# A change to a kernel

A Trainium2 kernel in raw Bass. Each change is traced through the code before it is run; then its result is given, and at the end why.

## The inputs

From the reference program:

~~~python
kernel_name = 'mk_xattn_ffn_d1_seqx_r8_f9c058'
~~~

The reference program's inputs, by name, type and shape:

~~~text
x: float32 [16, 56, 128]
ctx_1024: float32 [16, 1500, 128]
mask_BxSxS2_bf1: bool [16, 56, 1500]
L0_xattn_Wq: float32 [16, 128, 64]
L0_xattn_Wk: float32 [16, 128, 64]
L0_xattn_Wv: float32 [16, 128, 64]
L0_xattn_Wo: float32 [1024, 128]
L0_ffn_ln1_w: float32 [128]
L0_ffn_ln2_w: float32 [128]
L0_ffn_wq: float32 [128, 128]
L0_ffn_wk: float32 [128, 64]
L0_ffn_wv: float32 [128, 64]
L0_ffn_wo: float32 [128, 128]
L0_ffn_router_w: float32 [128, 8]
L0_ffn_w_gate: float32 [8, 128, 448]
L0_ffn_w_up: float32 [8, 128, 448]
L0_ffn_w_down: float32 [8, 448, 128]
~~~

## The kernel

This version passes the check below. Parts that the changes do not touch are left out, as marked.

~~~python
from contextlib import ExitStack
import concourse.bass as bass
from concourse import mybir
ALU = mybir.AluOpType
ACT = mybir.ActivationFunctionType
AX_X = mybir.AxisListType.X
F32 = mybir.dt.float32
F32R = mybir.dt.float32r
BF16 = mybir.dt.bfloat16
I32 = mybir.dt.int32
U8 = mybir.dt.uint8
B, SQ, D = 16, 56, 128
SK = 1500
H, DH = 16, 64
KT = 125
NT = SK // KT
HALF = H // 2 * SQ
COLS = H * SQ
UNITS = 2 * NT
SUMS = UNITS - 2
# ... lines 21 to 23 left out
DUOS, WIDE = E // 2, 2 * M
MT = 128
NM = WIDE // MT
STEPS = DUOS * 2 * NM
SPREAD_AT = (0, M // MT, M // MT + 1)
SPREADS = len(SPREAD_AT)
# ... lines 30 to 37 left out
NP = 6
LAG = 4
PAIRS = B // 2
ROW2 = 64
ROWS = ROW2 + SQ
CH = 500
NCH = SK // CH
HP = H // 2
MAXES = HP * NCH
# ... lines 47 to 53 stand in the diff
RSQRT_SEED, NEWTON_STEPS = 0x5F3759DF, 3
GSETS = 6
FOLD_AT, DEN_AT, PROJECT_AT, TURN_AT = (1, 2, 3, 4), 8, (9, 11, 12, 14, 16, 17, 19, 21), 21
TURN_ROWS_AT, QK_AT = 17, (19, 20, 21, 22)
QK_BANKS = (5, 6, 7, 4)
HEADS_FOLD = 4
HEADS_OUT = 2
def xattn_ffn_kernel(nc: bass.Bass, t, out):
    ctx, cross, attention = ExitStack(), ExitStack(), ExitStack()
    with ctx:
        def kept(name, shape, dtype=F32):
            return ctx.enter_context(nc.sbuf_tensor(name, shape, dtype))
        def sb(name, shape, dtype=F32):
            return cross.enter_context(nc.sbuf_tensor(name, shape, dtype))
        def own(name, shape, dtype=F32):
            return attention.enter_context(nc.sbuf_tensor(name, shape, dtype))
        def sem(name):
            return ctx.enter_context(nc.semaphore(name))
# ... lines 72 to 81 left out
        v_sel = kept("v_sel", [2 * SQ, D])
        w_left = sb("w_left", [2 * DH, H, D])
        w_right = sb("w_right", [2 * DH, H, D])
        wq, wv, wk, wo = w_left[0:DH], w_left[DH:2 * DH], w_right[0:DH], w_right[DH:2 * DH]
        a_w = sb("a_w", [D, H, D])
        row_sel = sb("row_sel", [ROW2, COLS])
        pair_sel = sb("pair_sel", [ROW2 + HP, HP, 2 * SQ])
        xn = sb("xn", [128, PAIRS, D])
        xnT = sb("xnT", [128, PAIRS, D])
# ... lines 91 to 97 stand in the diff
        max_part = sb("max_part", [2 * SQ, HP, NCH])
        max_all = sb("max_all", [2 * SQ, HP])
        def by_batch(i):
# ... lines 101 to 113 stand in the diff
        y_rows = sb("y_rows", [128, D])
        cross.close()
        z = kept("z", [128, PAIRS, D])
        zn = kept("zn", [128, PAIRS, D])
        hT = kept("hT", [D, PAIRS * 128])
        rank_tri = kept("rank_tri", [128, E, E])
        up_raw = kept("up_raw", [D, 2, WIDE])
        down_raw = kept("down_raw", [MT, NM, D])
        expert_sel_f = kept("expert_sel_f", [LOW + E, DUOS, SPREADS, MT])
        hT_twice = own("hT_twice", [D, B, 2 * SQ])
        turn_a, turn_b = own("turn_a", [D, 512]), own("turn_b", [D, 512])
        qT, kT = own("qT", [D, PAIRS * 128]), own("kT", [D, PAIRS * 128])
        causal_f = own("causal_f", [SQ, COLS])
        causal = own("causal", [SQ, COLS], BF16)
        ident_b = own("ident_b", [SQ, ROWS], BF16)
        v_heads = own("v_heads", [2 * SQ, B, HA // 2, 2 * DA + 2])
# ... lines 130 to 143 left out
        gate_cols = [kept(f"gate_cols{i}", [MT, HALF]) for i in range(2)]
        silu = [kept(f"silu{i}", [MT, HALF]) for i in range(NA)]
        act_raw = [kept(f"act_raw{i}", [MT, HALF]) for i in range(NA)]
        act_f = [kept(f"act_f{i}", [MT, HALF]) for i in range(NA)]
        act_hi = [kept(f"act_hi{i}", [MT, HALF], F32R) for i in range(NA)]
        act_lo = [kept(f"act_lo{i}", [MT, HALF], F32R) for i in range(NA)]
# ... lines 150 to 155 left out
        def bank(name):
            return ctx.enter_context(nc.psum_tensor(name, [128, 512], F32))
        scores = [bank(f"scores{i}") for i in range(2)]
# ... lines 159 to 162 left out
        s_wqk, s_wvo, s_const = sem("s_wqk"), sem("s_wvo"), sem("s_const")
        s_set = sem("s_set")
        s_step = sem("s_step")
        s_v_ones = sem("s_v_ones")
        s_clear = sem("s_clear")
        s_square = sem("s_square")
        s_gset = sem("s_gset")
        s_shset = sem("s_shset")
        s_fold = sem("s_fold")
# ... lines 172 to 186 stand in the diff
        s_y, s_y_add = sem("s_y"), sem("s_y_add")
        s_out = sem("s_out")
        s_small, s_mixed = sem("s_small"), sem("s_mixed")
        s_cast, s_twice = sem("s_cast"), sem("s_twice")
        s_zn, s_hT, s_hT_sb = sem("s_zn"), sem("s_hT"), sem("s_hT_sb")
        s_qk, s_rope, s_v, s_v_sb = sem("s_qk"), sem("s_rope"), sem("s_v"), sem("s_v_sb")
        s_kh, s_att, s_att_sub, s_att_exp = sem("s_kh"), sem("s_att"), sem("s_att_sub"), sem("s_att_exp")
        s_attT, s_attT_sb, s_ao, s_ao_sb = sem("s_attT"), sem("s_attT_sb"), sem("s_ao"), sem("s_ao_sb")
        s_aoT, s_aoT_sb, s_wo, s_z = sem("s_aoT"), sem("s_aoT_sb"), sem("s_wo"), sem("s_z")
# ... lines 196 to 213 left out
        block = ctx.enter_context(nc.Block())
        @block.sync
        def _(sp):
            sp.wait_ge(s_set, 1)
            for half in range(2):
                sp.dma_start(x_rows[ROW2 * half:ROW2 * half + SQ, :, :],
                             t["x"].rearrange("(t two) q d -> two q t d", two=2)[half]).then_inc(s_x, 16)
            for w, name in ((wq, "wqT"), (wk, "wkT")):
                sp.dma_start(w, t[name]).then_inc(s_wqk, 16)
            for c, name in ((ident, "ident"), (row_sel, "row_sel")):
                sp.dma_start(c[:], t[name]).then_inc(s_const, 16)
            sp.dma_start(pair_sel[ROW2:ROW2 + HP], t["pair_sel"]).then_inc(s_const, 16)
            def load(b):
# ... lines 227 to 233 stand in the diff
            sp.wait_ge(s_bias_k, NCH)
            for n, w in attn_w.items():
                sp.dma_start(w[:], t[f"attn_{n}"]).then_inc(s_small, 16)
# ... lines 237 to 250 stand in the diff
            for e in range(DUOS):
                if e:
                    sp.wait_ge(*low_parts(e - 1, 3))
                sp.dma_start(up_raw[:], t["w_up"][e]).then_inc(s_up_raw, 16)
                sp.dma_start(down_raw[:], t["w_down"][e]).then_inc(s_down_raw, 16)
            for c in range(2):
                sp.wait_ge(s_final, c + 1)
                for half in range(2):
                    sp.dma_start(out.rearrange("(t two) q d -> two q t d", two=2)[half][:, 4 * c:4 * c + 4],
                                 z[ROW2 * half:ROW2 * half + SQ, 4 * c:4 * c + 4, :]).then_inc(s_out, 16)
            sp.wait_ge(s_out, 64)
        @block.tensor
        def _(pe):
            banks = scores + outT
# ... lines 265 to 273 left out
            def fold_queries(pair, g):
                if g == 0:
                    pe.wait_ge(s_xq, pair + 1)
                elif g > 1:
                    pe.wait_ge(s_q_lo, 6 * pair + g - 1)
# ... lines 279 to 282 left out
            def max_scores(b, q, d, first=False):
                c, r = d // HP, d % HP
                if first and r == 0:
                    pe.wait_ge(s_kT_hi, c + 1)
                if q == 0 and d in (0, 2, 4, 6):
                    pe.wait_ge(s_q_hi, 3 * b + 1 + d // 2)
                elif q == 1 and d in (0, 4):
                    pe.wait_ge(s_q_hi, 3 * (b - 1) + 5 + d // 4)
                if not (first and d < 2):
                    pe.wait_ge(s_max_used, MAXES * b + d - 1)
                nc.tensor.matmul(maxs[d % 2][0:2 * SQ, 0:CH], q_hi[q][:, r * 2 * SQ:(r + 1) * 2 * SQ],
                                 kT_hi[q][:, c * CH:(c + 1) * CH], start=True, stop=True).then_inc(s_max, 1)
# ... lines 295 to 298 left out
            def score(b, q, u, first):
                ks, cs, out_ = slice(u // 2 * KT, u // 2 * KT + KT), slice(u % 2 * HALF, u % 2 * HALF + HALF), \
                    scores[u % 2][0:KT, 0:HALF]
                if first and u == 0:
                    pe.wait_ge(s_kT_lo, NCH)
                    pe.wait_ge(s_q_lo, 4)
                    pe.wait_ge(s_bias_k, NCH)
                if not (first and u < 2):
                    pe.wait_ge(s_p, UNITS * b + u - 1)
                nc.tensor.matmul(out_, kT_hi[q][:, ks], q_hi[q][:, cs], start=True, stop=False)
                nc.tensor.matmul(out_, kT_hi[q][:, ks], q_lo[q][:, cs], start=False, stop=False)
                nc.tensor.matmul(out_, kT_lo[q][:, ks], q_hi[q][:, cs], start=False, stop=False)
                if u < 2:
                    pe.wait_ge(s_shift, 2 * b + u + 1)
                nc.tensor.matmul(out_, bias_k[q][:, ks], shift[q][:, cs], start=False, stop=True).then_inc(s_scores, 1)
# ... lines 314 to 327 stand in the diff
                for h in range(H):
                    mm = nc.tensor.matmul(misc[1][ROW2 * q:ROW2 * q + SQ, h:h + 1], sums[q][:, h * SQ:(h + 1) * SQ],
                                          ones[0:KT, 0:1], start=True, stop=True)
                mm.then_inc(s_den, 1)
            def project(pair, g):
                if g == 1:
                    pe.wait_ge(s_inv, 2 * pair + 2)
                elif g > 1:
                    pe.wait_ge(s_y_add, H * pair + HEADS_OUT * (g - 1))
                for k in range(HEADS_OUT):
                    h = HEADS_OUT * g + k
                    mm = nc.tensor.matmul(misc[g % 2][0:ROWS, k * D:(k + 1) * D], o_pair[:, h, 0:ROWS], b_w[:, h, :],
                                          start=True, stop=True)
                mm.then_inc(s_y, 1)
            def step(b, q, pair=0, first=False, last=False):
                for u in range(UNITS):
                    chunks = [] if last else MAX_AT[q][u]
                    score(b, q, u, first)
                    for d in chunks[:-1]:
                        max_scores(b + 1, 1 - q, d)
                    if u >= LAG:
                        weigh(b, q, u - LAG, first)
                    elif not first:
                        weigh(b - 1, 1 - q, UNITS - LAG + u, False)
                    if not last:
                        if u in FOLD_AT and q == 1:
                            fold_queries(pair + 1, FOLD_AT.index(u))
                        for d in chunks[-1:]:
                            max_scores(b + 1, 1 - q, d)
                    if u == DEN_AT and not first:
                        denominators(b - 1, 1 - q)
                    if u in PROJECT_AT and q == 0 and not first:
                        project(pair, PROJECT_AT.index(u))
                    if u == TURN_AT and not last:
                        turn_maxima(b + 1)
                    if u == TURN_ROWS_AT and last:
                        turn_rows(0, s_zn, s_hT)
                    if u in QK_AT and last:
                        query_key(0, QK_AT.index(u))
            bank = scores + outT + maxs + misc
            def turn_rows(c, done, sem_):
                for i in range(4 * c, 4 * c + 4):
                    pe.wait_ge(done, i + 1)
# ... lines 371 to 392 left out
            for g in range(H // HEADS_FOLD):
# ... lines 394 to 402 left out
            with pe.Fori(0, PAIRS - 1) as i:
                step(2 * i + 1, 1, pair=i)
                step(2 * i + 2, 0, pair=i)
            step(B - 1, 1, last=True)
            for u in range(UNITS - LAG, UNITS):
                weigh(B - 1, 1, u, False)
            def batch(tile, b):
                return tile[:, ROW2 * b:ROW2 * b + SQ]
            def values(c):
# ... lines 412 to 419 left out
            def attend(i):
                if i < 2:
                    pe.wait_ge((s_p, s_o)[i], (UNITS * B, 2 * B)[i])
# ... lines 423 to 425 left out
                for c in range(2):
                    nc.tensor.matmul(bank[2 * (i % 2) + c][0:ROWS, 0:HALF], ident_b[:],
                                     causal[:, c * HALF:(c + 1) * HALF], start=True, stop=False)
                for h in range(2):
                    b = 2 * i + h
                    pe.wait_ge(s_kh, b + 1)
                    for c in range(2):
                        mm = nc.tensor.matmul(bank[2 * (i % 2) + c][ROW2 * h:ROW2 * h + SQ, 0:HALF], batch(qT, b),
# ... lines 434 to 453 left out
            def turn_output(i):
                pe.wait_ge(s_ao_sb, i + 1)
                if 0 < i < PAIRS - 1:
                    pe.wait_ge(s_z, i)
                nc.tensor.transpose(bank[out_banks(i)[1]][:, 0:ROWS], ao[i % 2][0:ROWS, :], ident[0:ROWS, 0:ROWS]) \
                    .then_inc(s_aoT, 1)
            def project_output(i):
                pe.wait_ge(s_aoT_sb, i + 1)
                nc.tensor.matmul(bank[out_banks(i)[2]][0:ROWS, 128:256], aoT[i % 2][:], attn_w["o"][:],
                                 start=True, stop=True).then_inc(s_wo, 1)
            pe.wait_ge(s_rope, 6)
            denominators(B - 1, 1)
            pe.wait_ge(s_o, 2 * B)
            for g in range(H // HEADS_OUT):
                if g == 4:
                    attend(0)
                project(PAIRS - 1, g)
            for i in range(PAIRS + 1):
                if i == 1:
                    attend(1)
                    pe.wait_ge(s_y_add, H * PAIRS)
                    values(0)
                    turn_rows(1, s_zn, s_hT)
                    for k in range(4):
                        query_key(1, k)
                    values(1)
# ... lines 480 to 501 left out
            def columns(tile, half):
                return tile[:, half * 512:half * 512 + 512].rearrange("p (b n) -> p b n", n=ROW2)[:, :, 0:SQ]
            def spread_gates(w):
                e, half = w // (2 * SPREADS), w // SPREADS % 2
# ... lines 506 to 509 left out
                o = bank[6 + w % 2][0:MT, 0:HALF]
                nc.tensor.matmul(o, expert_sel[:, e, w % SPREADS, :], columns(gateT, half), start=True, stop=True) \
                    .then_inc(s_gc, 1)
            def hidden(n):
                e, half, m = n // (2 * NM), n // NM % 2, n % NM
                ms = slice(MT * m, MT * m + MT)
                if n % (2 * NM) == 0:
                    pe.wait_ge(*low_parts(e, 2))
                if n in (0, NM):
                    pe.wait_ge(s_h_lo, half + 1)
                if m in SPREAD_AT and n:
                    spread_gates(spread_of(n))
                for k, (sem_, used) in enumerate(((s_gate, s_silu), (s_up, s_act_raw))):
                    if n >= 2:
                        pe.wait_ge(used, n - 1)
                    o = bank[2 * k + n % 2][0:MT, 0:HALF]
                    nc.tensor.matmul(o, up_hi[e % 2][:, k, ms], columns(h_hi, half), start=True, stop=False)
                    nc.tensor.matmul(o, up_hi[e % 2][:, k, ms], columns(h_lo, half), start=False, stop=False)
                    nc.tensor.matmul(o, up_lo[e % 2][:, k, ms], columns(h_hi, half), start=False, stop=True) \
                        .then_inc(sem_, 1)
            def down(n):
                e, half, m = n // (2 * NM), n // NM % 2, n % NM
                pe.wait_ge(*low_parts(e, 3))
                pe.wait_ge(s_act_lo, n + 1)
                o = bank[4 + half][:, 0:HALF]
                first, last = e == 0 and m == 0, e == DUOS - 1 and m == NM - 1
                nc.tensor.matmul(o, down_hi[e % 2][:, m, :], act_hi[n % NA][:], start=first, stop=False)
                nc.tensor.matmul(o, down_hi[e % 2][:, m, :], act_lo[n % NA][:], start=False, stop=False)
                nc.tensor.matmul(o, down_lo[e % 2][:, m, :], act_hi[n % NA][:], start=False, stop=last) \
# ... lines 539 to 564 left out
            turn_back(1)
        @block.scalar
        def _(act):
            banks = scores + outT
            def take_weights(which, g):
                act.wait_ge(s_fold, len(banks) * which + g + 1)
                nc.scalar.copy((a_w, b_w)[which][:, HEADS_FOLD * g:HEADS_FOLD * (g + 1), :], banks[g][:]) \
                    .then_inc(s_folded, 1)
            def split_keys(b, q, c):
# ... lines 574 to 584 stand in the diff
                nc.scalar.activation(bias_rows[:, c * CH:(c + 1) * CH], raw_mask[:, c * CH:(c + 1) * CH], ACT.Copy,
                                     bias=-BIG, scale=BIG).then_inc(s_bias_rows, 1)
            def mask_keys(b, q, c, first=False):
                if first and c == 0:
                    act.wait_ge(s_gset, GSETS)
                nc.scalar.activation(bias_k[q][0:SQ, c * CH:(c + 1) * CH], raw_mask[0:SQ, c * CH:(c + 1) * CH],
                                     ACT.Copy, bias=-BIG, scale=BIG).then_inc(s_bias_k, 1)
            def take_queries(pair, g):
                act.wait_ge(s_q, 4 * pair + g + 1)
                hs = slice(HEADS_FOLD * SQ * g, HEADS_FOLD * SQ * (g + 1))
                folded = misc[g % 2][:, 0:HEADS_FOLD * ROWS].rearrange("p (h n) -> p h n", h=HEADS_FOLD)
                nc.scalar.copy(q_hi[0][:, hs].rearrange("p (h n) -> p h n", n=SQ), folded[:, :, 0:SQ]).then_inc(s_q_hi, 1)
                nc.scalar.copy(q_next[:, hs].rearrange("p (h n) -> p h n", n=SQ), folded[:, :, ROW2:ROWS]) \
                    .then_inc(s_q_next, 1)
            def take_next_queries(half):
                hs = slice(half * HALF, (half + 1) * HALF)
# ... lines 601 to 607 stand in the diff
                nc.scalar.activation(p[u % NP][:], scores[u % 2][0:KT, 0:HALF], ACT.Exp, scale=SCALE).then_inc(s_p, 1)
            def take_output(b, q, half):
                act.wait_ge(s_pv, UNITS * b + UNITS - 1 + half)
                nc.scalar.copy(o_pair[:, HP * half:HP * (half + 1), ROW2 * q:ROW2 * q + SQ],
                               outT[half][:, 0:HALF].rearrange("p (h n) -> p h n", h=HP)).then_inc(s_o, 1)
            def step(b, q, pair=0, first=False, last=False):
                n = 1 - q
                for u in range(UNITS):
# ... lines 616 to 618 left out
                    if last:
                        continue
                    if u in (0, 5, 7):
                        split_keys(b + 1, n, (0, 5, 7).index(u))
                    if u in (2, 3, 4, 5) and q == 1:
                        take_queries(pair + 1, u - 2)
                    if u in (3, 4) and q == 0:
                        take_next_queries(u - 3)
                    if u in (0, 6, 8):
# ... lines 628 to 635 stand in the diff
                    split_keys(0, 0, g)
            mask_rows(0, 0)
            for g in range(H // HEADS_FOLD):
                take_queries(0, g)
            for c in range(1, NCH):
                mask_rows(0, c)
            for g in range(2):
                take_weights(1, g)
            for c in range(NCH):
# ... lines 645 to 652 stand in the diff
                step(2 * i + 2, 0)
            step(B - 1, 1, last=True)
            for half in range(2):
                take_output(B - 1, 1, half)
            bank = scores + outT + maxs + misc
            def twice(c):
                act.wait_ge(s_hT_sb, c + 1)
                for k in range(2):
                    nc.scalar.copy(hT_twice[:, 8 * c:8 * c + 8, SQ * k:SQ * k + SQ],
# ... lines 662 to 665 left out
            nc.scalar.copy(v_heads[:, :, :, 2 * DA:], v_sel[:].rearrange("p (h two d) -> p h two d", two=2, d=DA)[:, :, :, 0]
                           .unsqueeze(1).to_broadcast([2 * SQ, B, HA // 2, 2])).then_inc(s_v_ones, 1)
            act.wait_ge(s_mixed, 48)
            nc.scalar.copy(causal[:], causal_f[:]).then_inc(s_cast, 1)
            nc.scalar.copy(ident_b[:, 0:ROW2], ident[0:SQ, 0:ROW2]).then_inc(s_cast, 1)
            nc.scalar.copy(ident_b[:, ROW2:], ident[0:SQ, 0:SQ]).then_inc(s_cast, 1)
            def exponentials_a(i):
                act.wait_ge(s_att_sub, i + 1)
                nc.scalar.activation(att[i % 3][0:ROWS], att[i % 3][0:ROWS], ACT.Exp, scale=SCALE_A).then_inc(s_att_exp, 1)
            def take_attT(i):
# ... lines 676 to 678 left out
                for c in range(2):
                    nc.scalar.copy(attT[i % 2][:, 4 * c:4 * c + 4, :],
                                   bank[4 + c][0:2 * SQ, 0:4 * ROWS].rearrange("p (h n) -> p h n", h=4)) \
                        .then_inc(s_attT_sb, 1)
            def take_aoT(i):
# ... lines 684 to 686 left out
                nc.scalar.copy(aoT[i % 2][:], bank[out_banks(i)[1]][:, 0:ROWS]).then_inc(s_aoT_sb, 1)
            def split_expert(e, k):
# ... lines 689 to 691 left out
                if k < 2:
                    nc.scalar.copy(up_hi[e % 2][:, k, :], up_raw[:, k, :]).then_inc(s_w_hi, 1)
                else:
                    nc.scalar.copy(down_hi[e % 2][:], down_raw[:]).then_inc(s_w_hi, 1)
# ... lines 696 to 706 left out
            def take_gates(w):
# ... lines 708 to 710 left out
                nc.scalar.copy(gate_cols[w % 2][:], bank[6 + w % 2][0:MT, 0:HALF]).then_inc(s_gc_sb, 1)
            def silu_of(n):
# ... lines 713 to 715 left out
                nc.scalar.activation(silu[n % NA][:], bank[n % 2][0:MT, 0:HALF], ACT.Silu).then_inc(s_silu, 1)
            def high(n):
# ... lines 718 to 720 left out
                nc.scalar.copy(act_hi[n % NA][:], act_f[n % NA][:]).then_inc(s_act_hi, 1)
            def take_sum(c):
                act.wait_ge(s_moe_set, 1)
                act.wait_ge(s_down, STEPS - (1 - c) * NM)
                nc.scalar.copy(moeT[:, 512 * c:512 * c + 512].rearrange("p (b n) -> p b n", n=ROW2)[:, :, 0:SQ],
                               bank[4 + c][:, 0:HALF].rearrange("p (b n) -> p b n", n=SQ)).then_inc(s_moeT, 1)
            nc.scalar.copy(expert_sel[:], expert_sel_f[:]).then_inc(s_sel, 1)
            for c in range(2):
                act.wait_ge(s_h2_sb, c + 1)
                nc.scalar.copy(h_hi[:, 512 * c:512 * c + 512], hT[:, 512 * c:512 * c + 512]).then_inc(s_h_hi, 1)
            act.wait_ge(s_lmax, 1)
            nc.scalar.activation(gates[0:ROWS], gates[0:ROWS], ACT.Exp).then_inc(s_lexp, 1)
# ... lines 733 to 735 left out
            for c in range(2):
                act.wait_ge(s_gT, c + 1)
                nc.scalar.copy(gateT[0:E, 512 * c:512 * c + 512].rearrange("p (b n) -> p b n", n=128)[:, :, 0:ROWS],
# ... lines 739 to 754 left out
        def _(dve):
# ... lines 756 to 782 left out
            for i in range(PAIRS):
                nc.vector.tensor_scalar(xn[:, i, :], x_rows[:, i, :], moments[:, i, 0:1], nrm[:, 1, i:i + 1],
                                        ALU.subtract, ALU.mult).then_inc(s_xn, 1)
            dve.wait_ge(s_const, 48)
            for q in range(2):
                nc.vector.tensor_copy(shift[q][0:ROW2, :], row_sel[:]).then_inc(s_shset, 1)
            for half in range(2):
                dve.wait_ge(s_xT, half + 1)
                nc.vector.tensor_copy(xnT[:, 4 * half:4 * half + 4, :], maxs[half][:]).then_inc(s_xT_used, 1)
            def pick_queries(pair, first=False):
                if first:
                    dve.wait_ge(s_xT_used, 2)
                nc.vector.tensor_copy(xq[:], xnT[:, bass.ds(pair, 1), 0:ROWS].rearrange("p o n -> p (o n)")) \
                    .then_inc(s_xq, 1)
            def split_queries(pair, g):
                dve.wait_ge(s_q_next, 4 * pair + g + 1)
                hs = slice(HEADS_FOLD * SQ * g, HEADS_FOLD * SQ * (g + 1))
                folded = misc[g % 2][:, 0:HEADS_FOLD * ROWS].rearrange("p (h n) -> p h n", h=HEADS_FOLD)
# ... lines 801 to 807 stand in the diff
                c, r = d // HP, d % HP
                if first:
                    dve.wait_ge(s_max, d + 1)
                    dve.wait_ge(s_bias_rows, c + 1)
                    if d > 1:
                        dve.wait_ge(s_max_used, d - 1)
                nc.vector.tensor_tensor_reduce(out=masked[d % 2][:], in0=maxs[d % 2][0:2 * SQ, 0:CH],
                                               in1=bias_rows[:, c * CH:(c + 1) * CH], scale=1.0, scalar=-BIG / 2,
                                               op0=ALU.add, op1=ALU.max, accum_out=max_part[:, r, c:c + 1]) \
                    .then_inc(s_max_used, 1)
            def join_maxima(b):
                dve.wait_ge(s_max_used, MAXES * (b + 1))
                nc.vector.tensor_reduce(max_all[:], max_part[:], AX_X, ALU.max).then_inc(s_max_all, 1)
            def shift_rows(b, q):
                dve.wait_ge(s_maxT, b + 1)
                for half in range(2):
                    nc.vector.tensor_tensor(
                        shift[q][ROW2:ROW2 + HP, half * HALF:half * HALF + HALF].rearrange("p (r n) -> p r n", n=2 * SQ),
# ... lines 826 to 844 stand in the diff
                        dve.wait_ge(s_inv, 2 * (pair + 1))
                    else:
                        dve.wait_ge(s_y_add, H * pair + h)
                    ins = nc.vector.scalar_tensor_tensor(
                        out=rows if h == H - 1 else y_rows[0:ROWS, :], in0=misc[g % 2][0:ROWS, k * D:(k + 1) * D],
                        scalar=inv[0:ROWS, h:h + 1], in1=y_rows[0:ROWS, :] if h else rows,
                        op0=ALU.mult, op1=ALU.add)
                    ins.then_inc(s_y_add, 1)
            mean_sq, inv_rms = nrm[:, 2, :], nrm[:, 3, :]
            def layernorm(first, end):
                then(*[nc.vector.tensor_scalar(z[:, i, :], x_rows[:, i, :], moments[:, i, 0:1], nrm[:, 1, i:i + 1],
                                               ALU.subtract, ALU.mult) for i in range(first, end)])
            def squares(first, end):
                for i in range(first, end):
                    nc.vector.tensor_tensor_reduce(out=zn[:, i, :], in0=z[:, i, :], in1=z[:, i, :], scale=1.0,
# ... lines 860 to 867 left out
            bank = scores + outT + maxs + misc
# ... lines 869 to 884 left out
            def norms_step(u):
                done = PAIRS - 1
                late = [w[:, 0:done] for w in (nrm[:, 0, :], nrm[:, 1, :], mean_sq, inv_rms)]
                if u == 3:
                    dve.wait_ge(s_y_add, H * done)
# ... lines 890 to 909 left out
                        nc.vector.memset(w[:], 0.0).then_inc(s_clear, 1)
                if u == TURN_ROWS_AT + 1:
                    dve.wait_ge(s_small, 16 * SMALL)
                    take_turned(0, 0, s_hT, s_hT_sb)
                if u in (QK_AT[2], QK_AT[3] + 1):
                    rotate(0, (QK_AT[2], QK_AT[3] + 1).index(u))
            def step(b, q, pair=0, first=False, last=False):
                n = 1 - q
# ... lines 918 to 924 stand in the diff
                        for d in MAX_AT[q][u]:
                            take_maxima(b + 1, d)
                    if u == TURN_AT + 1 and not last:
                        shift_rows(b + 1, n)
                    if not first:
                        if u == DEN_AT + 1:
                            invert(b - 1, n)
                        if u - 1 in PROJECT_AT and q == 0:
                            add_heads(pair, PROJECT_AT.index(u - 1))
                    if last:
                        norms_step(u)
                        continue
# ... lines 937 to 943 stand in the diff
            for g in range(H // HEADS_FOLD):
                split_queries(0, g)
            for d in range(MAXES):
                take_maxima(0, d, first=True)
            join_maxima(0)
            shift_rows(0, 0)
            step(0, 0, first=True)
            with dve.Fori(0, PAIRS - 1) as i:
# ... lines 952 to 958 stand in the diff
                    nc.vector.tensor_tensor(
                        v_heads[:, 4 * g:4 * g + 4, :, 0:2 * DA],
                        bank[6 + g % 2][0:2 * SQ, :].rearrange("p (b h n) -> p b h n", b=4, n=2 * DA),
                        v_sel[:].rearrange("p (h n) -> p h n", n=2 * DA).unsqueeze(1)
# ... lines 963 to 969 stand in the diff
            latest = [w[:, PAIRS - 1:PAIRS] for w in (nrm[:, 0, :], nrm[:, 1, :], mean_sq, inv_rms)]
            rsqrt(latest[0], latest[1], latest[2])
            layernorm(PAIRS - 1, PAIRS)
            squares(PAIRS - 1, PAIRS)
            dve.wait_ge(s_square, PAIRS)
            mean_squares(PAIRS - 1, PAIRS)
            rsqrt(latest[2], latest[3], latest[0])
            rmsnorm(PAIRS - 1, PAIRS, s_zn)
# ... lines 978 to 980 left out
            def subtract_max(i):
                dve.wait_ge(s_att, i + 1)
                s_ = [bank[2 * (i % 2) + c][0:ROWS, 0:HALF].rearrange("p (h n) -> p h n", h=HP) for c in range(2)]
# ... lines 984 to 987 left out
                for c in range(2):
                    ins = nc.vector.tensor_tensor(
                        att[i % 3][0:ROWS, HP * c:HP * c + HP, :], s_[c],
                        att_max[0:ROWS, i, HP * c:HP * c + HP].unsqueeze(2).to_broadcast([ROWS, HP, SQ]), ALU.subtract)
# ... lines 992 to 1029 left out
            def split_expert(e, k):
                dve.wait_ge(s_w_hi, 3 * e + k + 1)
                if k < 2:
                    nc.vector.tensor_tensor(up_lo[e % 2][:, k, :], up_raw[:, k, :], up_hi[e % 2][:, k, :],
                                            ALU.subtract).then_inc(s_w_lo, 1)
                else:
                    nc.vector.tensor_tensor(down_lo[e % 2][:], down_raw[:], down_hi[e % 2][:],
                                            ALU.subtract).then_inc(s_w_lo, 1)
# ... lines 1038 to 1041 left out
            nc.vector.tensor_tensor(gates[0:ROWS], logits, gate_max[0:ROWS].unsqueeze(2).to_broadcast(R),
                                    ALU.subtract).then_inc(s_lmax, 1)
# ... lines 1044 to 1060 left out
            def activate(n):
# ... lines 1062 to 1065 left out
                nc.vector.tensor_tensor(act_raw[n % NA][:], bank[2 + n % 2][0:MT, 0:HALF], silu[n % NA][:], ALU.mult) \
# ... lines 1067 to 1069 left out
            for c in range(2):
                dve.wait_ge(s_gT_hi, c + 1)
                cols = slice(512 * c, 512 * c + 512)
                pick = lambda w: w.rearrange("p (b n) -> p b n", n=128)[:, :, 0:ROWS]
                nc.vector.tensor_tensor(pick(gateT[LOW:LOW + E, cols]), pick(bank[4 + c][0:E, :]), pick(gateT[0:E, cols]),
                                        ALU.subtract).then_inc(s_gT_lo, 1)
# ... lines 1076 to 1092 left out
                dve.wait_ge(s_moe, c + 1)
                rows = z[0:ROWS, 4 * c:4 * c + 4, :]
                nc.vector.tensor_tensor(rows, bank[7 - c][0:ROWS, :].rearrange("p (t n) -> p t n", n=D), rows, ALU.add) \
                    .then_inc(s_final, 1)
        @block.gpsimd
        def _(pool):
            for q in range(2):
                nc.gpsimd.memset(bias_k[q][0:ROW2, :].bitcast(F32), 0.0).then_inc(s_gset, 1)
                nc.gpsimd.memset(bias_k[q][ROW2:ROW2 + HP, :].bitcast(F32), 1.0).then_inc(s_gset, 1)
# ... lines 1102 to 1111 stand in the diff
                                        kT_hi[q][:, c * CH:(c + 1) * CH], ALU.subtract).then_inc(s_kT_lo, 1)
            def sum_probabilities(b, q, u):
                acc = sums[q][:, u % 2 * HALF:u % 2 * HALF + HALF]
                pool.wait_ge(s_p, UNITS * b + u + 1)
                if u < 4:
                    nc.gpsimd.tensor_tensor(acc, p[u - 2][:], p[u][:], ALU.add).then_inc(s_sum, 1)
                else:
                    pool.wait_ge(s_sum, SUMS * b + u - 3)
                    nc.gpsimd.tensor_tensor(acc, acc, p[u % NP][:], ALU.add).then_inc(s_sum, 1)
            def step(b, q, last=False):
                for u in range(UNITS):
                    if u >= 2:
# ... lines 1124 to 1135 stand in the diff
                step(2 * i + 2, 0)
            step(B - 1, 1, last=True)
            for b in range(B):
                if b % 8 == 0:
                    pool.wait_ge(s_rope, 6 * (b // 8) + 3)
                if b >= 4:
                    pool.wait_ge(s_att, (b - 4) // 2 + 1)
                nc.gpsimd.tensor_tensor(k_heads[b % 4][:],
                                        kT[:, ROW2 * b:ROW2 * b + SQ].unsqueeze(1).to_broadcast([D, HA, SQ]),
                                        head_sel[:].unsqueeze(2).to_broadcast([D, HA, SQ]), ALU.mult).then_inc(s_kh, 1)
            for k in range(3):
# ... lines 1147 to 1149 left out
                nc.gpsimd.tensor_tensor(low, raw, high, ALU.subtract).then_inc(s_w_lo_first, 1)
            pool.wait_ge(s_zn2, PAIRS)
            nc.gpsimd.memset(gateT[:].bitcast(F32), 0.0).then_inc(s_gT_set, 1)
            for c in range(2):
                pool.wait_ge(s_h_hi, c + 1)
                nc.gpsimd.tensor_tensor(h_lo[:, 512 * c:512 * c + 512], hT[:, 512 * c:512 * c + 512],
                                        h_hi[:, 512 * c:512 * c + 512], ALU.subtract).then_inc(s_h_lo, 1)
            nc.gpsimd.memset(moeT[:], 0.0).then_inc(s_moe_set, 1)
            for n in range(STEPS):
# ... lines 1159 to 1161 left out
                nc.gpsimd.tensor_tensor(act_lo[n % NA][:], act_f[n % NA][:], act_hi[n % NA][:], ALU.subtract) \
                    .then_inc(s_act_lo, 1)
def _constants():
    import numpy as np
    row_sel = np.zeros((ROW2, H, SQ), np.float32)
# ... lines 1167 to 1181 left out
    return {"cos": cos.astype(np.float32), "sin": sin.astype(np.float32),
            "causal": np.tile(causal, (1, HA)).astype(np.float32), "v_sel": v_sel.reshape(2 * SQ, D),
            "head_sel": np.repeat(np.eye(HA, dtype=np.float32), DA, axis=0), "expert_sel": high_and_low,
            "rank_tri": np.broadcast_to(np.tril(np.ones((E, E), np.float32), -1), (128, E, E)).copy(),
            "ident": np.eye(128, dtype=np.float32), "row_sel": row_sel.reshape(ROW2, COLS), "pair_sel": pair_sel}
def kernel(x, ctx_1024, mask_BxSxS2_bf1, L0_xattn_Wq, L0_xattn_Wk, L0_xattn_Wv, L0_xattn_Wo, L0_ffn_ln1_w,
# ... lines 1188 to 1193 left out
    ctx = np.asarray(ctx_1024)
    wk = np.asarray(L0_ffn_wk)
    turned = np.arange(D) // DA * DA + (np.arange(D) + DA // 2) % DA
    arrays = {
        "x": c(x),
        "ctxT": c(ctx.transpose(0, 2, 1)),
        "ctx": c(ctx.reshape(B, NT, KT, D).transpose(0, 2, 1, 3)).reshape(B, KT, NT * D),
        "mask": c(mask_BxSxS2_bf1).view(np.uint8),
# ... lines 1202 to 1204 left out
        "wo": c(np.asarray(L0_xattn_Wo).reshape(H, DH, D).transpose(1, 0, 2)),
# ... lines 1206 to 1221 left out
    out = nc.dram_tensor("out", (B, SQ, D), F32, kind="ExternalOutput").ap()
# ... lines 1223 to 1225 left out
~~~

## The check

Each version is built for the chip and then run in the instruction-level simulator with its race detector on. The run must end, and the outputs must be finite and agree with the reference within bounds. A version can fail by a data race, a semaphore race, a deadlock, NaN or inf, wrong values, a read of memory that it has not written, or a refusal by the build. The simulator fills memory that was never written with NaN and refuses most reads of bytes that still belong to an earlier tile. The race detector takes semaphore waits and drains, with what follows from them, as order. Queue order serves between TensorE's matmuls and transposes, except in the row-tile case below; on another engine it does not order a compute instruction's write after an earlier compute instruction's read, whatever the distance. It also counts as data races, when nothing orders them, two engines on one PSUM bank and 32-partition quadrant, reads included; two matmuls from different row tiles of one tiling mode into one bank and quadrant; and two Pool instructions in which different Q7 cores both read or both write the same 16 partitions, the cores being counted from each operand's start partition. A wait on an engine's compute instruction covers its earlier compute instructions. Most reads of SBUF or PSUM bytes last written under another tensor's name are refused, padding included.

## Change 1, to the kernel above

~~~diff
--- before.py
+++ after.py
@@ -47,7 +47,6 @@
 BIG = 2.0 ** 100
 SCALE = float(1.0 / SQ ** 0.5)
 LN_EPS = 1e-5
-SPLIT_V = 512
 MAX_COUNT = ((0, 0, 0, 0, 1, 1, 2, 2, 2, 2, 1, 2, 1, 1, 2, 1, 2, 1, 1, 2, 0, 0, 0, 0),
              (0, 0, 0, 0, 0, 1, 2, 1, 2, 2, 1, 2, 1, 2, 2, 1, 2, 1, 2, 2, 0, 0, 0, 0))
 MAX_AT = [[range(sum(c[:u]), sum(c[:u + 1])) for u in range(UNITS)] for c in MAX_COUNT]
@@ -91,7 +90,7 @@
         xq = sb("xq", [D, ROWS])
         q_next = sb("q_next", [D, COLS])
         raw_kT = sb("raw_kT", [D, SK])
-        raw_v = sb("raw_v", [KT, NT * D])
+        values_of = [sb(f"values{i}", [KT, NT * D]) for i in range(2)]
         raw_mask = sb("raw_mask", [2 * SQ, SK], U8)
         bias_rows = sb("bias_rows", [2 * SQ, SK], BF16)
         masked = [sb(f"masked{i}", [2 * SQ, CH], BF16) for i in range(2)]
@@ -101,13 +100,11 @@
             return (sb(f"kT_hi{i}", [D, SK], F32R), sb(f"kT_lo{i}", [D, SK], F32R),
                     sb(f"bias_k{i}", [ROW2 + HP, SK], F32R),
                     sb(f"shift{i}", [ROW2 + HP, COLS], F32R), sb(f"q_hi{i}", [D, COLS], F32R),
-                    sb(f"q_lo{i}", [D, COLS], F32R), sb(f"v_hi{i}", [KT, NT * D], F32R), sb(f"v_lo{i}", [KT, NT * D], F32R))
-        kT_hi, kT_lo, bias_k, shift, q_hi, q_lo, v_hi, v_lo = zip(by_batch(0), by_batch(1))
+                    sb(f"q_lo{i}", [D, COLS], F32R))
+        kT_hi, kT_lo, bias_k, shift, q_hi, q_lo = zip(by_batch(0), by_batch(1))
         ones = sb("ones", [128, 128])
         b_w = sb("b_w", [D, H, D])
         p = [sb(f"p{i}", [KT, HALF]) for i in range(NP)]
-        p_hi = [sb(f"p_hi{i}", [KT, HALF], F32R) for i in range(NP)]
-        p_lo = [sb(f"p_lo{i}", [KT, HALF], F32R) for i in range(NP)]
         sums = [sb(f"sums{i}", [KT, COLS]) for i in range(2)]
         o_pair = sb("o_pair", [D, H, 128])
         inv = sb("inv", [128, H])
@@ -172,15 +169,16 @@
         s_folded = sem("s_folded")
         s_xn = sem("s_xn")
         s_xT, s_xT_used = sem("s_xT"), sem("s_xT_used")
-        s_raw_kT, s_raw_v, s_raw_mask = sem("s_raw_kT"), sem("s_raw_v"), sem("s_raw_mask")
-        s_kT_hi, s_kT_lo, s_v_hi, s_v_lo = sem("s_kT_hi"), sem("s_kT_lo"), sem("s_v_hi"), sem("s_v_lo")
+        s_raw_kT, s_raw_mask = sem("s_raw_kT"), sem("s_raw_mask")
+        s_values = [sem(f"s_values{i}") for i in range(2)]
+        s_kT_hi, s_kT_lo = sem("s_kT_hi"), sem("s_kT_lo")
         s_bias_rows, s_bias_k = sem("s_bias_rows"), sem("s_bias_k")
         s_xq, s_q, s_q_hi, s_q_lo = sem("s_xq"), sem("s_q"), sem("s_q_hi"), sem("s_q_lo")
         s_q_next = sem("s_q_next")
         s_max, s_max_used, s_max_all = sem("s_max"), sem("s_max_used"), sem("s_max_all")
         s_max_seen = sem("s_max_seen")
         s_maxT, s_shift = sem("s_maxT"), sem("s_shift")
-        s_scores, s_p, s_p_lo = sem("s_scores"), sem("s_p"), sem("s_p_lo")
+        s_scores, s_p = sem("s_scores"), sem("s_p")
         s_pv = sem("s_pv")
         s_sum = sem("s_sum")
         s_den, s_inv, s_o = sem("s_den"), sem("s_inv"), sem("s_o")
@@ -227,7 +225,7 @@
                 sp.dma_start(raw_kT[:], t["ctxT"][b]).then_inc(s_raw_kT, 16)
                 for half in range(2):
                     sp.dma_start(raw_mask[SQ * half:SQ * half + SQ], t["mask"][b]).then_inc(s_raw_mask, 16)
-                sp.dma_start(raw_v[:], t["ctx"][b]).then_inc(s_raw_v, 16)
+                sp.dma_start(values_of[0][:], t["ctx"][b]).then_inc(s_values[0], 16)
             load(0)
             for w, name in ((wv, "wvT"), (wo, "wo")):
                 sp.dma_start(w, t[name]).then_inc(s_wvo, 16)
@@ -237,14 +235,17 @@
             for c, name in ((router, "router"), (ln_w, "ln_w"), (cos_t, "cos"), (sin_t, "sin"),
                             (head_sel, "head_sel"), (v_sel, "v_sel")):
                 sp.dma_start(c[:], t[name]).then_inc(s_small, 16)
-            with sp.Fori(1, B) as b:
+            def load_next(b):
                 sp.wait_ge(s_kT_lo, NCH * b)
-                sp.dma_start(raw_kT[:], t["ctxT"][bass.ds(b, 1)].rearrange("o p n -> (o p) n")).then_inc(s_raw_kT, 16)
-                sp.wait_ge(s_v_lo, NCH * b)
-                sp.dma_start(raw_v[:], t["ctx"][bass.ds(b, 1)].rearrange("o p n -> (o p) n")).then_inc(s_raw_v, 16)
+                sp.dma_start(raw_kT[:], t["ctxT"][b]).then_inc(s_raw_kT, 16)
+                sp.wait_ge(s_bias_k, NCH * b)
                 for half in range(2):
-                    sp.dma_start(raw_mask[SQ * half:SQ * half + SQ],
-                                 t["mask"][bass.ds(b, 1)].rearrange("o p n -> (o p) n")).then_inc(s_raw_mask, 16)
+                    sp.dma_start(raw_mask[SQ * half:SQ * half + SQ], t["mask"][b]).then_inc(s_raw_mask, 16)
+                if b >= 2:
+                    sp.wait_ge(s_pv, UNITS * (b - 1))
+                sp.dma_start(values_of[b % 2][:], t["ctx"][b]).then_inc(s_values[b % 2], 16)
+            for b in range(1, B):
+                load_next(b)
             sp.wait_ge(s_o, 2 * B - 2)
             for c, name in ((causal_f, "causal"), (rank_tri, "rank_tri"), (expert_sel_f, "expert_sel")):
                 sp.dma_start(c[:], t[name]).then_inc(s_mixed, 16)
@@ -314,14 +315,12 @@
             def weigh(b, q, u, first):
                 j, half = u // 2, u % 2
                 vs, out_ = slice(j * D, (j + 1) * D), outT[half][:, 0:HALF]
-                if first and u == 0:
-                    pe.wait_ge(s_v_lo, NCH)
+                if u == 0:
+                    pe.wait_ge(s_values[q], 8 * b + 16 - 8 * q)
                 if j == 0 and not first:
                     pe.wait_ge(s_o, 2 * b - 1 + half)
-                pe.wait_ge(s_p_lo, UNITS * b + u + 1)
-                nc.tensor.matmul(out_, v_hi[q][:, vs], p_hi[u % NP][:], start=(j == 0), stop=False)
-                nc.tensor.matmul(out_, v_hi[q][:, vs], p_lo[u % NP][:], start=False, stop=False)
-                nc.tensor.matmul(out_, v_lo[q][:, vs], p_hi[u % NP][:], start=False, stop=(j == NT - 1)) \
+                pe.wait_ge(s_p, UNITS * b + u + 1)
+                nc.tensor.matmul(out_, values_of[q][:, vs], p[u % NP][:], start=(j == 0), stop=(j == NT - 1)) \
                     .then_inc(s_pv, 1)
             def denominators(b, q):
                 pe.wait_ge(s_sum, SUMS * (b + 1))
@@ -574,11 +573,6 @@
                 if c == 0:
                     act.wait_ge(s_raw_kT, 16 * (b + 1))
                 nc.scalar.copy(kT_hi[q][:, c * CH:(c + 1) * CH], raw_kT[:, c * CH:(c + 1) * CH]).then_inc(s_kT_hi, 1)
-            def split_values(b, q, c):
-                if c == 0:
-                    act.wait_ge(s_raw_v, 16 * (b + 1))
-                nc.scalar.copy(v_hi[q][:, c * SPLIT_V:(c + 1) * SPLIT_V], raw_v[:, c * SPLIT_V:(c + 1) * SPLIT_V]) \
-                    .then_inc(s_v_hi, 1)
             def mask_rows(b, c):
                 if c == 0:
                     act.wait_ge(s_raw_mask, 32 * (b + 1))
@@ -601,7 +595,6 @@
                 nc.scalar.copy(q_hi[1][:, hs], q_next[:, hs]).then_inc(s_q_hi, 1)
             def exponentials(b, u, first):
                 act.wait_ge(s_scores, UNITS * b + u + 1)
-                nc.scalar.activation(p_hi[u % NP][:], scores[u % 2][0:KT, 0:HALF], ACT.Exp, scale=SCALE)
                 if not (first and u < NP):
                     w = (u - NP) % UNITS
                     act.wait_ge(s_sum, SUMS * (b if u >= NP else b - 1) + (w - 1 if w >= 2 else w + 1))
@@ -628,8 +621,6 @@
                         mask_rows(b + 1, (0, 6, 8).index(u))
                     if u in (9, 10, 11):
                         mask_keys(b + 1, n, u - 9)
-                    if u in (13, 15, 17):
-                        split_values(b + 1, n, (u - 13) // 2)
             for g in range(len(banks)):
                 take_weights(0, g)
                 if g < NCH:
@@ -645,8 +636,6 @@
                 mask_keys(0, 0, c, first=True)
             for g in range(2, len(banks)):
                 take_weights(1, g)
-            for c in range(NCH):
-                split_values(0, 0, c)
             step(0, 0, first=True)
             with act.Fori(0, PAIRS - 1) as i:
                 step(2 * i + 1, 1, pair=i)
@@ -801,7 +790,8 @@
                 nc.vector.tensor_tensor(q_lo[0][:, hs].rearrange("p (h n) -> p h n", n=SQ), folded[:, :, 0:SQ],
                                         q_hi[0][:, hs].rearrange("p (h n) -> p h n", n=SQ), ALU.subtract) \
                     .then_inc(s_q_lo, 1)
-            def split_next_queries(half):
+            def split_next_queries(b, half):
+                dve.wait_ge(s_q_hi, 3 * b + 5 + half)
                 hs = slice(half * HALF, (half + 1) * HALF)
                 nc.vector.tensor_tensor(q_lo[1][:, hs], q_next[:, hs], q_hi[1][:, hs], ALU.subtract).then_inc(s_q_lo, 1)
             def take_maxima(b, d, first=False):
@@ -826,19 +816,13 @@
                         pair_sel[ROW2:ROW2 + HP, HP // 2 * half:HP // 2 * (half + 1)],
                         misc[0][ROW2:ROW2 + HP, 0:2 * SQ].unsqueeze(1).to_broadcast([HP, HP // 2, 2 * SQ]), ALU.mult) \
                         .then_inc(s_shift, 1)
-            def split_probabilities(b, u, first):
-                dve.wait_ge(s_p, UNITS * b + u + 1)
-                nc.vector.tensor_tensor(p_lo[u % NP][:], p[u % NP][:], p_hi[u % NP][:], ALU.subtract) \
-                    .then_inc(s_p_lo, 1)
-            def invert(b, q, last=False):
-                if last:
-                    dve.wait_ge(s_den, b + 1)
+            def invert(b, q):
+                dve.wait_ge(s_den, b + 1)
                 rows = slice(ROW2 * q, ROW2 * q + SQ)
                 nc.vector.reciprocal(inv[rows, :], misc[1][rows, 0:H]).then_inc(s_inv, 1)
-            def add_heads(pair, g, last=False):
+            def add_heads(pair, g):
                 rows = x_rows[0:ROWS, bass.ds(pair, 1), :].rearrange("p o n -> p (o n)")
-                if last:
-                    dve.wait_ge(s_y, H // HEADS_OUT * pair + g + 1)
+                dve.wait_ge(s_y, H // HEADS_OUT * pair + g + 1)
                 for k in range(HEADS_OUT):
                     h = HEADS_OUT * g + k
                     if h == 0:
@@ -918,7 +902,6 @@
                 for u in range(UNITS):
                     if u == 0 and q == 1 and not last:
                         pick_queries(pair + 1)
-                    split_probabilities(b, u, first)
                     if MAX_AT[q][u] and not last:
                         dve.wait_ge(s_max, MAXES * (b + 1) + MAX_AT[q][u][-1] + 1)
                         dve.sem_inc(s_max_seen, 1)
@@ -937,7 +920,7 @@
                     if u in (2, 3, 4, 5) and q == 1:
                         split_queries(pair + 1, u - 2)
                     if u in (4, 5) and q == 0:
-                        split_next_queries(u - 4)
+                        split_next_queries(b, u - 4)
                     if u == TURN_AT - 1:
                         join_maxima(b + 1)
             pick_queries(0, first=True)
@@ -952,7 +935,7 @@
                 step(2 * i + 1, 1, pair=i)
                 step(2 * i + 2, 0, pair=i)
             step(B - 1, 1, pair=PAIRS - 1, last=True)
-            invert(B - 1, 1, last=True)
+            invert(B - 1, 1)
             def place_values(c):
                 for g in (2 * c, 2 * c + 1):
                     dve.wait_ge(s_v, g + 1)
@@ -963,7 +946,7 @@
                         .to_broadcast([2 * SQ, 4, HA // 2, 2 * DA]), ALU.mult) \
                         .then_inc(s_v_sb, 1)
             for g in range(H // HEADS_OUT):
-                add_heads(PAIRS - 1, g, last=True)
+                add_heads(PAIRS - 1, g)
             dve.wait_ge(s_y_add, H * PAIRS)
             then(nc.vector.bn_stats(stats[:, PAIRS - 1, :], x_rows[:, PAIRS - 1, :]))
             variances(PAIRS - 1, PAIRS)
@@ -1102,10 +1085,6 @@
             pool.wait_ge(s_gset, GSETS - 2)
             nc.gpsimd.memset(o_pair[:], 0.0).then_inc(s_gset, 1)
             nc.gpsimd.memset(inv[:], 0.0).then_inc(s_gset, 1)
-            def split_values(b, q, c):
-                pool.wait_ge(s_v_hi, NCH * b + c + 1)
-                cs = slice(c * SPLIT_V, (c + 1) * SPLIT_V)
-                nc.gpsimd.tensor_tensor(v_lo[q][:, cs], raw_v[:, cs], v_hi[q][:, cs], ALU.subtract).then_inc(s_v_lo, 1)
             def split_keys(b, q, c):
                 pool.wait_ge(s_kT_hi, NCH * b + c + 1)
                 nc.gpsimd.tensor_tensor(kT_lo[q][:, c * CH:(c + 1) * CH], raw_kT[:, c * CH:(c + 1) * CH],
@@ -1124,12 +1103,8 @@
                         sum_probabilities(b, q, u)
                     if u in (7, 9, 11) and not last:
                         split_keys(b + 1, 1 - q, (u - 7) // 2)
-                    if u in (14, 16, 18) and not last:
-                        split_values(b + 1, 1 - q, (u - 14) // 2)
             for c in range(NCH):
                 split_keys(0, 0, c)
-            for c in range(NCH):
-                split_values(0, 0, c)
             step(0, 0)
             with pool.Fori(0, PAIRS - 1) as i:
                 step(2 * i + 1, 1)
~~~

### Trace

1. Hunks in order.
- `SPLIT_V` goes. `raw_v`, `v_hi`, `v_lo`, `p_hi`, `p_lo` go; `values_of[0..1]` [125, 1536] fp32 appear.
- Semaphores `s_raw_v`, `s_v_hi`, `s_v_lo`, `s_p_lo` go; `s_values[0..1]` appear.
- SP: `load` targets `values_of[0]`; the register loop becomes the static `load_next(b)`, with waits on `s_kT_lo`, `s_bias_k`, `s_pv`.
- PE: `weigh` becomes one fp32 matmul waiting on `s_values[q]` and `s_p`.
- ACT: `split_values` and the `p_hi` activation go.
- DVE: `split_probabilities` goes; `split_next_queries` waits on `s_q_hi`; `invert` and `add_heads` always wait on `s_den` and `s_y`.
- Pool: `split_values` goes.

2. Does the values semaphore count match? `8 * b + 16 - 8 * q`: b=0,q=0 gives 16; b=1,q=1 gives 16; b=2 gives 32; b=15 gives 128. Each buffer gets one DMA of 16 per two batches, eight in all, so 128. The counts agree. The b=2 load is issued after `s_pv` >= 24, which follows PE's wait for 16, so no two loads in flight share a semaphore.

3. Can a load overwrite values in use? Load b waits `UNITS * (b - 1)`. For b=2 that is 24, all of batch 0; for b=15 it is 336, batches 0 to 13. Batch 14 sits in the other buffer. Closed by that wait.

4. `raw_mask` is read by `mask_rows` (ACT u 0, 6, 8) and `mask_keys` (u 9 to 11). `s_bias_k` >= 3b means the last `mask_keys` of batch b-1 is done, and it covers ACT's earlier `mask_rows`. `raw_kT` waits for Pool's `s_kT_lo`, which itself follows ACT's copy. Both hold.

5. Could SP block the rest? The mask for b+1 is needed at ACT u=0 of step b. SP must first pass load b's wait of 24(b-1), met at u=3 of step b-1. No cycle.

6. Can ACT overwrite `p[u % NP]` while PE still reads it? `exponentials(b,u)` waits for score u. PE issues weigh(u-5) before score(u), and the slot's previous user is unit u-6. PE completes matmuls in program order, and a wait on an engine's compute instruction covers its earlier compute instructions. Pool's read is covered by the remaining `s_sum` wait. Across a batch boundary, score(b,u) follows weigh(b-1,19+u), while the slot's last user was 18+u. This closes too. The fp32 operands in SBUF with an fp32 PSUM output are legal.

7. DVE no longer waits on `s_p` each unit. Does `take_maxima` still see `bias_rows`? In a q=0 step, d=8 (c=1) is at u=9; PE's score there waited `s_p` >= 24b+8, so exp 7 is done, after `mask_rows` at u=6. d=16 is at u=14, after the write at u=8. d=0 is at u=4, with `s_p` >= 24b+3. PE's `s_max` carries these to DVE. For the write after read, ACT's first `mask_rows` follows score(b,0), which waited `s_shift`, after `join_maxima(b)`. Ordered.

8. `split_next_queries(b, half)` waits 3b+5+half. PE's own wait for the same data is 3(b'-1)+5 with b' = b+1, the same number. The new `s_y` and `s_den` waits count 8 per pair and 1 per batch, and agree.

9. The removed `s_p_lo` wait was also PE's wait on DVE. At each weigh(b,·,u), PE knew DVE had reached `split_probabilities(b,u)`. Which PE writes leaned on that? The candidates are the `misc` banks that DVE reads.

10. Step q=1, not last: `fold_queries` g=0 at u=1 waits `s_xq`, from `pick_queries` at DVE u=0, which covers every DVE read of the previous step. `denominators` at u=8 writes `misc[1]`; DVE's last `split_queries` is in unit 5. PE's d=4 at u=8 waits for d=2 done, which is DVE unit 6. Ordered.

11. Step q=0: `denominators` at u=8 follows `s_shift`, taken at u=0 and 1 from DVE unit 22 of the q=1 step. That covers `invert` in unit 9 and the splits. `project` g=1 waits `s_inv`, and later ones wait `s_y_add`. `turn_maxima` has lines left out, so its waits are not claimed.

12. Last step (b=15, q=1), after step 14 (q=0, pair 6). In step 14 PE issues project g=7 at u=21 into `misc[1]`. DVE reads it in unit 22, by `add_heads(6, 7)`, whose `in0=misc[g % 2][0:ROWS, ...]` covers partitions 0 to 119 of `misc[1]`. Within unit 22, `shift_rows(b + 1, n)` comes before `add_heads`, so `s_shift` = 32 does not cover that read.

13. PE in the last step up to u=8: score waits `s_p` (ACT) and `s_shift` up to 2·15+2 = 32. No `fold_queries` runs (`if not last`), so there is no `s_xq` wait. No `max_scores` runs (`chunks = [] if last`), so there is no `s_max_used` wait. weigh waits `s_values`, `s_o` (ACT) and `s_p` (ACT). At u=8 `denominators(14, 0)` waits only `s_sum` >= 22·15 = 330 (Pool), then writes `misc[1][0:56, h:h+1]`.

14. Is there an indirect path from `add_heads(6, 7)` to that write? ACT's printed waits are `s_scores`, `s_sum` and, for outputs, `s_pv`. Pool's are `s_p` and its own `s_sum`. The last `s_y_add` wait PE passed was project g=7: 16·6+12 = 108, while g=7 brings 111 and 112. `s_max_seen` is incremented before the maxima of step 14, ahead of unit 22, so whoever waits for it gains nothing. Three lines of ACT's step are left out; nothing printed suggests a DVE wait there. Before the change, weigh(15,1,0) at u=4 waited `s_p_lo` = 361, issued by DVE after all of step 14. That edge is gone and nothing printed replaces it.

15. Both accesses hit bank `misc[1]`, quadrants 0 and 1: a DVE read and a TensorE write. The Trainium skill's page "PSUM — Partial Sum Buffer" says two engines on one bank and quadrant collide even at different addresses, so disjoint columns would not help.

16. A further place: `cross` shrinks, and later tensors reuse its bytes. `values_of[1]`, live through the last step, now sits where `raw_mask`, `bias_rows` and others were. Late tensors whose sizes are left out may land there, for example `k_heads`, which Pool writes after only `s_rope`. This cannot be settled from the printed lines; it would also be a race. Space itself falls.

17. Weighing: counts, loads and numerics look sound. The missing DVE to PE edge in the last step rests on printed code, and the race detector goes by order, not by timing. Forecast: a data race on `misc[1]` between `add_heads(6, 7)` and `denominators(14, 0)`.

Verdict before the run: it fails with a data race (chance of passing: 9 in 100).

### Result

The version failed with a data race.

~~~text
PsumBankConflict: PSUM bank conflict (core 0): PE WRITE(misc1) and the earlier DVE READ(misc1) both use PSUM bank 7, partitions 0-31, and nothing orders them: the earlier instruction is DVE instruction #1040 and engine PE is only synchronized with DVE instructions through #1038.
Prior Instruction I-4509 : DVE TensorScalarPtr wait:S[s_y_add]>=R[DVE_tmp_4506] out=[dt.float32@x_rows_set:R[DVE_tmp_4367][[1024, 120], [1, 128]]] in=[dt.float32@misc1_set+128:[[512, 120], [1, 128]], dt.float32@inv_set+15:[[16, 120], [1, 1]], dt.float32@y_rows_set:[[128, 120], [1, 128]]] op0=AluOpType.mult reverse0=False op1=AluOpType.add reverse1=False apply_transpose=False is_tensor_scalar_addr=False is_scalar_tensor_tensor=True is_tensor_tensor_scan=False negate_second_output=False  update:S[s_y_add]++1
Current Instruction I-1400 :  PE Matmult wait:S[s_sum]>=330 out=[dt.float32@misc1_set:[[512, 56], [1, 1]]] in=[dt.float32@ones_set:[[128, 125], [1, 1]], dt.float32@sums0_set:[[896, 125], [1, 56]]] start_tensor_calc=True stop_tensor_calc=True tile_size=(128, 64) tile_position=(0, 0) 
~~~

## Trying a fix

Steps 12 to 14 found this. `misc1_set+128` and `inv_set+15` mark head 15 in `add_heads(6, 7)`, DVE #1040; #1038 is likely the second `shift_rows` instruction, covered by `s_shift`. The PE write, waiting `s_sum` 330, is `denominators(14, 0)`. It needs `s_y_add` at 112.

~~~diff
--- before.py
+++ after.py
@@ -354,4 +354,6 @@
                         for d in chunks[-1:]:
                             max_scores(b + 1, 1 - q, d)
+                    if u == DEN_AT and last:
+                        pe.wait_ge(s_y_add, H * (PAIRS - 1))
                     if u == DEN_AT and not first:
                         denominators(b - 1, 1 - q)
~~~

Seven pairs of 16 heads give 112, reached by `add_heads(6, 7)` itself, so PE writes `misc[1]` only after that read. From PE the heads need only instructions of step 14 and earlier, already issued, so no cycle arises. Space is unchanged. The remaining risk is step 16: `values_of[1]`, live through the last step, may share bytes with late tensors such as `kT`, `causal_f` or `k_heads`, which the first fault would have hidden. Chance of passing: 62 in 100.

The patched version passed the check.

The pass confirms that the `s_y_add` wait is enough, and that no second fault the checker can see lay behind the first; the patched version was not run on a chip. It cures the fault with no surplus order: 112 is the count of the last head read. Given up is only PE's freedom to run ahead of DVE at u = 8 of the last step. The byte sharing feared in the forecast, a guess at left-out lines, raised no fault.

## Why change 1 failed

The rule, in the message and the PSUM page: two engines on one bank and quadrant need an order, whatever their columns. The removed `s_p_lo` wait gave it. A chip would be harmed if the two overlapped. A later read is unsafe for h = 14, also unordered: it takes columns 0 to 127, and the write changes 0 to 15; h = 15 takes columns 128 to 255. How often that timing arises is not run.

The trace in hindsight. The forecast was right, and by the true cause. Steps 12 to 14 decided it. Step 14 leaned on three left-out ACT lines, and the message settles that they bring no order. Step 11 left `turn_maxima` open, and step 16 guessed where late tensors such as `k_heads` land. The patched version keeps both places unchanged and passed, so the checker finds no fault there; on a chip they are not run.

To carry over. When a per-unit producer wait is removed because its operand is gone, list every pair of accesses that the wait also ordered, among them in PSUM any two by different engines on one bank and quadrant, reads included, and in SBUF any two on the same bytes of which at least one writes. Check the first and last steps separately, where conditional calls drop the waits that cover the middle steps.
